# A change to a kernel

A Trainium2 kernel in raw Bass. Each change is traced through the code before it is run; then its result is given, and at the end why.

## The inputs

From the reference program:

~~~python
kernel_name = 'mk_adaln_ffn_d2_seqx_r4_1f9117'
~~~

The reference program's inputs, by name, type and shape:

~~~text
x: float32 [4, 512, 512]
fside_BxSxS_0: float32 [4, 512, 512]
cond_512: float32 [4, 128]
L0_cond_w: float32 [512]
L0_cond_u: float32 [512]
L0_ffn_gate_up_packed: int32 [2816, 64]
L0_ffn_gate_up_scales: float16 [4, 2816]
L0_ffn_down_packed: int32 [512, 176]
L0_ffn_down_scales: float16 [11, 512]
L1_cond_w: float32 [512]
L1_cond_u: float32 [512]
L1_ffn_ln_gamma: float32 [512]
L1_ffn_ln_beta: float32 [512]
L1_ffn_spline_bases: float32 [64, 8, 16]
L1_ffn_spline_slopes: float32 [64, 8, 16]
L1_ffn_output_scale: float32 [64]
~~~

## The kernel

This version passes the check below. Parts that the changes do not touch are left out, as marked.

~~~python
from contextlib import ExitStack
import concourse.bass as bass
import numpy as np
from concourse import mybir
B, T, C = 4, 512, 512
P = 128
CT = C // P
TC = T // P
NCH = B * TC
INNER = 1408
PAIRS = INNER // P
TD = 128
TILES, SLICE, GRID = 64, 8, 16
CLUSTERS = TILES // 8
FULL = 2
REST = PAIRS - 4 * FULL
BIG = float(2.0 ** 126)
SEED = float(0x7EF311C3)
E30 = float(np.exp(np.float64(30.0)))
SELECT_AT = 2
UNPACK = (2, 2, 1, 1, 1, 1, 1, 1, 1, 1, 0)
GATHER_AT = 3
IN_DRAM = (0, 1, 2, 3, 4, 5, 6, 7, 12, 13)
BY_ACT = (8, 9, 10, 11)
BY_DVE = (14, 15)
PLACES0 = (0, 2, 3, 4, 6, 8, 9, 10, 11, 12, 14)
PLACES = (-1, 2, 4, 5, 7, 8, 10, 11, 12, 13)
ROUND = float(2 ** 23)
SEED_E = 0.0506
# ... lines 30 to 33 left out
    quot, _ = np.polynomial.polynomial.polydiv(num, np.array([1.0, -1.0]))
# ... lines 35 to 38 left out
def build_program(nc, xT, kT, x, cond, w0, w1, u0, u1, gu_pack, gu_scale, dn_pack, dn_scale,
                  gamma, beta, bases, slopes, oscale, out):
    f32, f16, bf16 = mybir.dt.float32, mybir.dt.float16, mybir.dt.bfloat16
    i32, u16 = mybir.dt.int32, mybir.dt.uint16
    ALU, ACT, AX = mybir.AluOpType, mybir.ActivationFunctionType, mybir.AxisListType.X
# ... lines 44 to 54 left out
    with ctx:
        def sb(name, shape, dt):
            return ctx.enter_context(nc.sbuf_tensor(name, shape, dt))
        def sem(name):
            return ctx.enter_context(nc.semaphore(name))
        wg_hi = sb("wg_hi", [P, CT, 2 * INNER], f16)
        wg_lo = sb("wg_lo", [P, CT, 2 * INNER], bf16)
        wd_hi = sb("wd_hi", [P, PAIRS, C], f16)
        wd_lo = sb("wd_lo", [P, PAIRS, C], bf16)
# ... lines 64 to 72 left out
        E = sb("E", [P, T], f32)
        vs = sb("vs", [P, 2, T], f32)
        ekv = sb("ekv", [P, T], f32)
        EU = sb("EU", [P, 2, T], f32)
        F = sb("F", [P, 2, 2, T], f32)
        G = sb("G", [P, 2, 2, T], f32)
# ... lines 79 to 104 left out
        sc = sb("sc", [P, B], f32)
        half = sb("half", [P, 1], f32)
        stat = sb("stat", [P, 9, TC], f32)
        shq = sb("shq", [P, 3], i32)
        junk = sb("junk", [P, 2, C], bf16)
        ones = sb("ones", [TILES, P], bf16)
        iota16 = sb("iota16", [P, GRID], bf16)
# ... lines 112 to 117 left out
        lookr = sb("lookr", [TILES, 4], f32)
        look_part = sb("look_part", [TILES, 3, 4], bf16)
        z_w = z[:, TC:NCH, :].rearrange("p a b -> p (a b)")
        z_i, z_u = z_w.bitcast(i32), z_w.bitcast(u16)
        DN = (FULL + REST) * C
        gp_i = z_i[:, 0:2 * INNER]
        dp_i = z_i[:, 2 * INNER:2 * INNER + DN]
        PIECE, GP, NBUF = 1024, 4 * INNER, 3
        code = [z_u[:, o:o + PIECE] for o in (0, PIECE, 2 * PIECE + DN)]
        dn_u = z_u[:, 2 * PIECE:2 * PIECE + DN]
        dn_a = z_u[:, GP:GP + DN].bitcast(bf16)
        dn_b = z_u[:, GP + DN:GP + 2 * DN].bitcast(bf16)
        hh = h_hi[:, :, :].rearrange("p a b -> p (a b)")
        hl = h_lo[:, :, :].rearrange("p a b -> p (a b)")
        gu_u = hl[:, DN:DN + 2 * INNER].bitcast(u16)
        gu_a = hh[:, DN:DN + 2 * INNER].bitcast(bf16)
        gs_h = xf[:, :, :].rearrange("p a b -> p (a b)").bitcast(f16)[:, 0:2 * INNER]
        gu_b = gs_h.bitcast(bf16)
        ds_h = hh[:, 0:DN]
        KNOTS = SLICE * GRID
# ... lines 138 to 148 left out
        ps = ctx.enter_context(nc.psum_tensor("ps", [P, 8, 512], f32))
# ... lines 150 to 153 left out
        names = ("side_loaded_0 side_loaded_1 first_rows_loaded channels_loaded rows_loaded "
                 "gate_up_codes_loaded down_codes_loaded gate_up_scales_loaded down_scales_loaded "
                 "decay_inputs_loaded late_inputs_loaded spline_tables_loaded out_stored numbers_made "
                 "half_set scales_high scales_low weights_high weights_low cond_summed cond_tanh_ready "
                 "decay_scale_ready rate_exp_ready mixing_scales_ready shifts_set words_shifted "
                 "words_packed code_placed sign_carried value_masked slopes_summed slope_signs_ready "
                 "slope_diagonal_ready slope_signs_spread slope_signs_copied ranks_ready ranges_started "
                 "identity_ready side_capped exp_ready value_scaled exp_value_ready own_exp_ready "
                 "own_exp_scaled edge_set forward_scanned backward_scanned own_value_ready "
# ... lines 163 to 175 left out
        SSQ, RS, SUM, NMEAN, VAR, RSTD, VAREPS, SSQEPS, NBIAS = range(9)
        def rev(ap):
            return ap[:, ::-1]
        unpack = []
        for j in range(PAIRS):
            cols = slice(2 * P * j, 2 * P * (j + 1))
            unpack.append(([(gu_u[:, cols], 4 * m) for m in range(CT)], CT, 2 * P, (gu_a, gu_b, cols),
                           (wg_hi[:, :, cols], wg_lo[:, :, cols])))
        for i in range(FULL):
            for m in (0, 2):
                cols, tiles = slice(C * i, C * (i + 1)), slice(CT * i + m, CT * i + m + 2)
                unpack.append(([(dn_u[:, cols], 4 * m), (dn_u[:, cols], 4 * m + 4)], 2, C, (dn_a, dn_b, cols),
                               (wd_hi[:, tiles, :], wd_lo[:, tiles, :])))
        for t, n in ((0, 2), (2, 1)):
            cols = slice(C * (FULL + t), C * (FULL + t + n))
            tiles = slice(CT * FULL + t, CT * FULL + t + n)
            unpack.append(([(dn_u[:, C * (FULL + t + i):C * (FULL + t + i + 1)], 0) for i in range(n)], n, C,
                           (dn_a, dn_b, cols), (wd_hi[:, tiles, :], wd_lo[:, tiles, :])))
        done = 0
        for i, u in enumerate(unpack):
            done += u[1]
            unpack[i] = (*u, done)
        def value(i):
            return code[i % NBUF][:, 0:unpack[i][1] * unpack[i][2]].bitcast(f16).rearrange("p (m n) -> p m n", m=unpack[i][1])
        def factor(i, scales):
            _, nt, n, (_, _, cols), _, _ = unpack[i]
            if i >= PAIRS + 4:
                return scales[:, cols].rearrange("p (m n) -> p m n", m=nt)
            return scales[:, cols].unsqueeze(1).broadcast_to([P, nt, n])
        def unpack_with(j):
            return list(range(5, PAIRS + 6))[sum(UNPACK[:j]):sum(UNPACK[:j + 1])]
        places = [PLACES0] + [PLACES] * (B - 2) + [()]
# ... lines 208 to 221 left out
        def addend(i):
            return q1[:, i, :] if i < CT else Tg[:, i - CT, :]
        def chosen_bank(b):
            half_bank = ps[0:TILES, (5, 5, 6, 0)[b], :].bitcast(bf16)
            return half_bank[:, (b == 1) * TC * P:((b == 1) + 1) * TC * P]
        def table_bank(i):
            return (3, 4, 5, 6, 5, 6, 1, 2)[i]
        def ffn_bank(j, part):
            return ps[:, (2 * j + part) % FB, :]
        def y_bank(c):
            return ps[:, Y0 + c % YB, :]
        block = ctx.enter_context(nc.Block())
        @block.sync
        def _(sp):
            def load_k(n):
                b, m, _ = steps[first_of[n]]
                if n >= 2:
                    sp.wait_ge(s["own_exp_ready"], last_of[n - 2] + 1)
                    sp.wait_ge(s["value_scaled"], n - 1)
                    sp.wait_ge(s["side_capped"], n - 1)
                sp.dma_start(kbuf[:, n % 2, :], kT[m, :, b, :]).then_inc(s["side_loaded_%d" % (n % 2)], 16)
            def load_x(b):
                if b > 0:
                    sp.wait_ge(s["input_low"], 4 * b)
                sp.dma_start(xTb[:, :, :], xT[:, :, b, :].rearrange("m p t -> p m t")).then_inc(s["channels_loaded"], 16)
            load_k(0)
            for l, (wv, uv) in enumerate(((w0, u0), (w1, u1))):
                sp.dma_start(wl[:, l, :], wv).then_inc(s["decay_inputs_loaded"], 16)
                sp.dma_start(ul[:, l, :], uv).then_inc(s["decay_inputs_loaded"], 16)
            sp.dma_start(Tg[:, 1, :], cond.rearrange("(o b) t -> o (b t)", o=1).broadcast_to([P, B * TD])).then_inc(s["decay_inputs_loaded"], 16)
            sp.dma_start(gp_i, gu_pack).then_inc(s["gate_up_codes_loaded"], 16)
            sp.dma_start(gs_h, gu_scale).then_inc(s["gate_up_scales_loaded"], 16)
            load_k(1)
            load_x(0)
            sp.dma_start(dp_i, dn_pack).then_inc(s["down_codes_loaded"], 16)
            sp.dma_start(ds_h, dn_scale).then_inc(s["down_scales_loaded"], 16)
            sp.dma_start(Tg[0:TILES, 0, 0:SLICE * GRID], slopes.rearrange("t j g -> t (j g)")).then_inc(s["late_inputs_loaded"], 16)
            sp.dma_start(gam[:, :], gamma.rearrange("(o n) -> o n", o=1).broadcast_to([P, C])).then_inc(s["late_inputs_loaded"], 16)
            sp.dma_start(bet[:, :], beta.rearrange("(o n) -> o n", o=1).broadcast_to([P, C])).then_inc(s["late_inputs_loaded"], 16)
            sp.dma_start(z[:, 0:TC, :], x[0].rearrange("(c p) n -> p c n", p=P)).then_inc(s["first_rows_loaded"], 16)
            for n in range(2, 10):
# ... lines 263 to 292 left out
        def _(g):
# ... lines 294 to 313 left out
            def exponentials(n):
                g.wait_ge(s["exp_ready"], n + 1)
                g.wait_ge(s["value_scaled"], n + 1)
                if n > 0:
                    g.wait_ge(s["forward_scanned"], 2 * last_of[n - 1] + 2)
                g.tensor_tensor(ekv[:, :], E[:, :], vs[:, n % 2, :], ALU.mult).then_inc(s["exp_value_ready"], 1)
# ... lines 320 to 328 left out
            def slot(k):
                if k < len(steps) and fresh[k]:
                    exponentials(shares[k])
                seeded(k - 1)
            def split_base(b, ms=range(CT)):
                for m in ms:
                    g.wait_ge(s["input_high"], 4 * b + m + 1)
                    g.tensor_tensor(base_lo[:, m, :], xTb[:, m, :], base_hi[:, m, :], ALU.subtract).then_inc(s["input_low"], 1)
            def slope_signs():
                g.wait_ge(s["slope_signs_ready"], 1)
                g.affine_select(out=sgn[0:TILES, :].rearrange("p (t j) -> p t j", j=SLICE),
                                in_=ts[0:TILES, 1, 0:SLICE].unsqueeze(1).broadcast_to([TILES, TILES, SLICE]),
                                compare_op=ALU.is_equal, fill=0.0, base=0,
                                pattern=[[-1, TILES], [0, SLICE]], channel_multiplier=1).then_inc(s["slope_diagonal_ready"], 1)
            def low_product(i):
                _, nt, n, (_, sb_, cols), (_, lo), _ = unpack[i]
                g.wait_ge(s["value_masked"], i + 1)
                g.wait_ge(s["scales_low"], 1 if i < PAIRS else 2)
                g.tensor_tensor(lo, value(i), factor(i, sb_), ALU.mult).then_inc(s["weights_low"], 1)
            exponentials(0)
            for k in range(1, 7):
                slot(k)
                if k >= 2:
                    low_product(k - 2)
                if k == 3:
                    slope_signs()
                if k == 5:
                    split_base(0)
            def rows(t, first=True, second=True, scan=None, weigh=None):
                c, c1 = t % TC, (t - 1) % TC
                if second:
                    g.wait_ge(s["variance_ready"], t)
                    g.tensor_tensor(stat[:, RSTD, c1:c1 + 1], stat[:, VAREPS, c1:c1 + 1], half[:, :], ALU.pow).then_inc(s["variance_root"], 1)
                if first:
                    g.wait_ge(s["y_mean_square"], t + 1)
                    g.tensor_tensor(stat[:, RS, c:c + 1], stat[:, SSQEPS, c:c + 1], half[:, :], ALU.pow).then_inc(s["y_root"], 1)
                if scan is not None and fresh[scan]:
                    exponentials(shares[scan])
                if second:
                    g.wait_ge(s["normalised"], t)
                    g.tensor_tensor(xf[:, c1, :], xf[:, c1, :], gam[:, :], ALU.mult).then_inc(s["gamma_applied"], 1)
                if weigh is not None:
                    seeded(weigh)
                if first:
                    g.wait_ge(s["mixed_ready"], t + 1)
                    g.tensor_tensor(z[:, t, :], z[:, t, :], xf[:, c, :], ALU.add).then_inc(s["residual_added"], 1)
# ... lines 375 to 381 left out
            def mix(b, i):
                scan, weigh, _ = mixing(b, i)
                if scan is not None and fresh[scan] and i < PAIRS:
                    exponentials(shares[scan])
                if weigh is not None:
                    seeded(weigh)
# ... lines 388 to 416 left out
        def _(a):
            a.wait_ge(s["decay_inputs_loaded"], 16 * 5)
            a.activation(wl[:, :, :], wl[:, :, :], ACT.Exp).then_inc(s["rate_exp_ready"], 1)
            a.wait_ge(s["rate_exp_ready"], 1)
            a.activation(wl[:, :, :], wl[:, :, :], ACT.Exp, scale=-1.0).then_inc(s["rate_exp_ready"], 1)
            a.wait_ge(s["cond_summed"], 1)
            a.activation(tf[:, 1, :], tf[:, 0, :], ACT.Tanh, scale=0.5).then_inc(s["cond_tanh_ready"], 1)
            def compact(n, dst, src, waits):
                a.wait_ge(s["words_shifted"], waits)
                if n == 1:
                    a.wait_ge(s["words_packed"], 1)
                a.activation(dst, src.bitcast(u16)[:, ::2], ACT.Copy).then_inc(s["words_packed"], 1)
            def sign_carry(i):
                n = unpack[i][1] * unpack[i][2]
                a.wait_ge(s["code_placed"], unpack[i][5])
                a.activation(code[i % NBUF][:, 0:n], code[i % NBUF][:, 0:n], ACT.Copy, bias=float(0x7000)).then_inc(s["sign_carried"], 1)
            def exponentials(n):
                b, m, _ = steps[first_of[n]]
                a.wait_ge(s["side_capped"], n + 1)
                a.activation(E[:, :], E[:, :], ACT.Exp).then_inc(s["exp_ready"], 1)
                if n >= 2:
                    a.wait_ge(s["own_value_ready"], last_of[n - 2] + 1)
                    a.wait_ge(s["exp_value_ready"], n - 1)
                a.activation(vs[:, n % 2, :], kbuf[:, n % 2, :], ACT.Copy, scale=sc[:, b:b + 1]).then_inc(s["value_scaled"], 1)
            def own_exp(k):
                b, m, l = steps[k]
# ... lines 443 to 449 left out
            def seed(k):
                i = k % 2
                a.wait_ge(s["denominator_floored"], k + 1)
                a.activation(F[:, i, 0, :].bitcast(i32), G[:, i, 0, :].bitcast(i32), ACT.Copy, scale=-1.0, bias=SEED).then_inc(s["seed_ready"], 1)
# ... lines 454 to 462 left out
            def tanh_x(b, m):
                if m == 0:
                    a.wait_ge(s["channels_loaded"], 16 * (b + 1))
                a.activation(xTb[:, m, :], xTb[:, m, :], ACT.Tanh, scale=0.5).then_inc(s["gate_tanh_ready"], 1)
            def slot(k):
                if k >= 2:
                    squares(k - 2)
                if fresh[k]:
                    exponentials(shares[k])
                own_exp(k)
                if k >= 1:
                    seed(k - 1)
                if steps[k][2] == 0:
                    tanh_x(steps[k][0], steps[k][1])
            def split_base(b, ms=range(CT)):
                for m in ms:
                    a.wait_ge(s["input_ready"], 4 * b + m + 1)
                    if b > 0:
                        a.wait_ge(s["up_ready"], PAIRS * b)
                    a.activation(base_hi[:, m, :], xTb[:, m, :], ACT.Copy).then_inc(s["input_high"], 1)
            a.wait_ge(s["mixing_scales_ready"], 3)
            slot(0)
            compact(0, gu_u, gp_i, 1)
            a.wait_ge(s["gate_up_scales_loaded"], 16)
            a.activation(gu_a, gs_h, ACT.Copy, scale=4096.0).then_inc(s["scales_high"], 1)
            sign_carry(0)
            slot(1)
            for k in range(2, 7):
# ... lines 491 to 496 left out
                if steps[k][2] == 0:
                    tanh_x(steps[k][0], steps[k][1])
                if k == 2:
                    compact(1, dn_u, dp_i, 3)
                if k == 3:
                    a.wait_ge(s["words_packed"], 2)
                    a.wait_ge(s["down_scales_loaded"], 16)
                    a.activation(dn_a, ds_h, ACT.Copy, scale=16384.0).then_inc(s["scales_high"], 1)
                    a.wait_ge(s["slopes_summed"], 1)
                    a.activation(ts[0:TILES, 1, 0:SLICE], ts[0:TILES, 0, 0:SLICE], ACT.Sign).then_inc(s["slope_signs_ready"], 1)
                if k == 5:
                    split_base(0)
            def rows(t, first=True, second=True, third=True, mixes=(None, None, None)):
                c, c1, c2 = t % TC, (t - 1) % TC, (t - 2) % TC
                if second:
                    a.wait_ge(s["mean_ready"], t)
                    a.activation(junk[:, 1, :], xf[:, c1, :], ACT.Square, bias=stat[:, NMEAN, c1:c1 + 1],
                                 accum_out=stat[:, VAR, c1:c1 + 1]).then_inc(s["deviations_summed"], 1)
                    a.wait_ge(s["deviations_summed"], t)
                    a.activation(stat[:, VAREPS, c1:c1 + 1], stat[:, VAR, c1:c1 + 1], ACT.Copy, scale=1.0 / C, bias=1e-5).then_inc(s["variance_ready"], 1)
                if first:
                    a.wait_ge(s["y_ready"], t + 1)
                    a.activation(junk[:, 0, :], y_bank(c), ACT.Square, accum_out=stat[:, SSQ, c:c + 1]).then_inc(s["y_squares_summed"], 1)
                    a.wait_ge(s["y_squares_summed"], t + 1)
                    a.activation(stat[:, SSQEPS, c:c + 1], stat[:, SSQ, c:c + 1], ACT.Copy, scale=1.0 / C, bias=1e-6 / 64.0).then_inc(s["y_mean_square"], 1)
                if third:
                    a.wait_ge(s["beta_applied"], t - 1)
                    if t > 2:
                        a.wait_ge(s["tile_scores_ready"], t - 2)
                    a.activation(sgn[:, :], xf[:, c2, :], ACT.Sign).then_inc(s["signs_ready"], 1)
                if second:
                    a.wait_ge(s["variance_root"], t)
                    a.activation(stat[:, NBIAS, c1:c1 + 1], stat[:, NMEAN, c1:c1 + 1], ACT.Copy, scale=stat[:, RSTD, c1:c1 + 1]).then_inc(s["shift_ready"], 1)
                    a.wait_ge(s["shift_ready"], t)
                    a.wait_ge(s["residual_added"], t)
                    a.activation(xf[:, c1, :], xf[:, c1, :], ACT.Identity, scale=stat[:, RSTD, c1:c1 + 1],
                                 bias=stat[:, NBIAS, c1:c1 + 1]).then_inc(s["normalised"], 1)
                if first and mixes[1] is not None:
                    seed(mixes[1])
                if first and mixes[0] is not None and fresh[mixes[0]]:
                    exponentials(shares[mixes[0]])
                if first:
                    a.wait_ge(s["x1_ready"], t + 1)
                    a.activation(y_bank(c), z[:, t, :], ACT.Tanh, scale=0.5).then_inc(s["x1_tanh_ready"], 1)
                    if mixes[2] is not None:
                        squares(mixes[2])
                    a.wait_ge(s["mixed_ready"], t + 1)
                    a.activation(stat[:, NMEAN, c:c + 1], stat[:, SUM, c:c + 1], ACT.Copy, scale=-1.0 / C).then_inc(s["mean_ready"], 1)
# ... lines 545 to 566 left out
            def mix(b, i):
                scan, weigh, _ = mixing(b, i)
                if scan is not None:
                    if fresh[scan] and i < PAIRS:
                        exponentials(shares[scan])
                    own_exp(scan)
                if weigh is not None and i < PAIRS:
                    seed(weigh)
                if weigh is not None and steps[weigh][2] == 0:
                    tanh_x(*steps[weigh][:2])
# ... lines 577 to 641 left out
            def turn_chosen(b):
                pe.wait_ge(s["tile_chosen"], b + 1 + (b == B - 1))
                for c in range(TC):
                    nc.tensor.transpose(chosen_bank(b)[:, c * P:(c + 1) * P], onehot[:, TC * b + c, :], identh[:, :]).then_inc(s["chosen_turned"], 1)
# ... lines 646 to 734 left out
        def _(v):
            count = {}
            def await_step(sem, n):
                count[sem] = count.get(sem, 0) + n
                v.wait_ge(sem, count[sem])
            def link(ins, sem=s["chain_step"]):
                ins.then_inc(sem, 1)
                await_step(sem, 1)
            def code_bits(i):
                tiles, nt, n, _, _, _ = unpack[i]
                if i >= PAIRS:
                    v.wait_ge(s["words_packed"], 2)
                if i >= NBUF:
                    v.wait_ge(s["weights_low"], i - NBUF + 1)
                    v.wait_ge(s["weights_high"], i - NBUF + 1)
                for m, (src, shift) in enumerate(tiles):
                    left = 9 - shift
                    nc.vector.tensor_scalar(code[i % NBUF][:, m * n:(m + 1) * n], src, abs(left), 0x1E00,
                                            ALU.logical_shift_left if left > 0 else ALU.logical_shift_right,
                                            ALU.bitwise_and).then_inc(s["code_placed"], 1)
            def products(i):
                _, nt, n, (sa, _, _), (hi, _), _ = unpack[i]
                v.wait_ge(s["sign_carried"], i + 1)
                bits = code[i % NBUF][:, 0:nt * n]
                nc.vector.tensor_scalar(bits, bits, 0x8FFF, None, ALU.bitwise_and).then_inc(s["value_masked"], 1)
                v.wait_ge(s["value_masked"], i + 1)
                v.wait_ge(s["scales_low"], 1 if i < PAIRS else 2)
                nc.vector.tensor_tensor(hi, value(i), factor(i, sa), ALU.mult).then_inc(s["weights_high"], 1)
            def exponentials(n):
                v.wait_ge(s["side_loaded_%d" % (n % 2)], 16 * (n // 2 + 1))
                if n > 0:
                    v.wait_ge(s["exp_value_ready"], n)
                    v.wait_ge(s["forward_scanned"], 2 * last_of[n - 1] + 2)
                nc.vector.tensor_scalar(E[:, :], kbuf[:, n % 2, :], 30.0, None, ALU.min).then_inc(s["side_capped"], 1)
            def scans(k):
                b, m, l = steps[k]
                i = k % 2
                d = decay_ps[:, (l * CT + m) * B + b:(l * CT + m) * B + b + 1]
                v.wait_ge(s["exp_ready"], shares[k] + 1)
                if k >= 2:
                    v.wait_ge(s["quotient_ready"], k - 1)
                for dst, src in enumerate((E, ekv)):
                    if dst == 1:
                        v.wait_ge(s["exp_value_ready"], shares[k] + 1)
                    nc.vector.tensor_tensor_scan(F[:, i, dst, :], d.broadcast_to([P, T]), src[:, :], 0.0,
                                                 ALU.mult, ALU.add).then_inc(s["forward_scanned"], 1)
                v.wait_ge(s["forward_scanned"], 2 * k + 2)
                nc.vector.tensor_scalar(edge_ps.unsqueeze(2), F[:, i, :, T - 1:T], turn[:, l, m, b:b + 1], None,
                                        ALU.mult).then_inc(s["edge_set"], 1)
                v.wait_ge(s["edge_set"], k + 1)
                for dst in range(2):
                    nc.vector.tensor_tensor_scan(rev(G[:, i, dst, :]), d.broadcast_to([P, T]), rev(F[:, i, dst, :]),
                                                 edge_ps[:, dst:dst + 1], ALU.mult, ALU.add).then_inc(s["backward_scanned"], 1)
            def own_weight(k):
                b, m, l = steps[k]
                i = k % 2
                v.wait_ge(s["own_exp_scaled"], k + 1)
                v.wait_ge(s["backward_scanned"], 2 * k + 2)
                nc.vector.scalar_tensor_tensor(F[:, i, 1, :], own_ps, cap[:, l, m, b:b + 1], vs[:, shares[k] % 2, :],
                                               ALU.min, ALU.mult).then_inc(s["own_value_ready"], 1)
# ... lines 795 to 829 left out
            def weigh_and_divide(w, r):
                add_own(w)
                first_factor(r)
                floor_under(w)
                second_factor(r)
                gate_input(r)
            def slot(k):
                if fresh[k]:
                    exponentials(shares[k])
                if k >= 1:
                    own_weight(k - 1)
                weigh_and_divide(k - 1 if k >= 1 else None, k - 2 if k >= 2 else None)
                scans(k)
            v.wait_ge(s["numbers_made"], 1)
            nc.vector.tensor_scalar(shq[:, 1:2], shq[:, 0:1], 6, 4, ALU.logical_shift_right, ALU.logical_shift_left).then_inc(s["shifts_set"], 1)
            nc.vector.tensor_scalar(shq[:, 2:3], shq[:, 0:1], 4, 2, ALU.logical_shift_right, ALU.logical_shift_left).then_inc(s["shifts_set"], 1)
            v.wait_ge(s["decay_inputs_loaded"], 16 * 5)
            nc.vector.tensor_reduce(tf[:, 0, :], Tg[:, 1, :].rearrange("p (b t) -> p b t", b=B), axis=AX, op=ALU.add).then_inc(s["cond_summed"], 1)
            v.wait_ge(s["cond_tanh_ready"], 1)
            v.wait_ge(s["rate_exp_ready"], 2)
            nc.vector.tensor_scalar(tf[:, 2, :], tf[:, 1, :], 0.25, 0.75, ALU.mult, ALU.add).then_inc(s["decay_scale_ready"], 1)
            nc.vector.tensor_scalar(sc[:, :], tf[:, 1, :], 0.05, 0.45, ALU.mult, ALU.add).then_inc(s["mixing_scales_ready"], 1)
            v.wait_ge(s["decay_scale_ready"], 1)
            flat = [t[:, :, :, :].rearrange("p l m b -> p (l m b)") for t in (decay, kappa, cap, floor)]
            link(nc.vector.tensor_tensor(decay[:, :, :, :].rearrange("p l m b -> p (l m) b"),
# ... lines 855 to 860 left out
            link(nc.vector.tensor_tensor(turn[:, :, :, :].rearrange("p l m b -> p (l m b)"), decay_ps, flat[1], ALU.mult))
            nc.vector.tensor_scalar(flat[2], flat[1], E30, None, ALU.mult).then_inc(s["mixing_scales_ready"], 1)
            nc.vector.tensor_scalar(flat[3], flat[1], 1e-8, None, ALU.mult).then_inc(s["mixing_scales_ready"], 1)
            v.wait_ge(s["mixing_scales_ready"], 3)
            slot(0)
            v.wait_ge(s["shifts_set"], 2)
            v.wait_ge(s["gate_up_codes_loaded"], 16)
            nc.vector.tensor_scalar(gp_i, gp_i, shq[:, 1:2], None, ALU.logical_shift_right).then_inc(s["words_shifted"], 1)
            exponentials(1)
            own_weight(0)
            v.wait_ge(s["words_packed"], 1)
            code_bits(0)
            weigh_and_divide(0, None)
            scans(1)
            v.wait_ge(s["gate_up_scales_loaded"], 16)
            v.wait_ge(s["scales_high"], 1)
            nc.vector.scalar_tensor_tensor(gu_b, gs_h, 4096.0, gu_a, ALU.mult, ALU.subtract).then_inc(s["scales_low"], 1)
            v.wait_ge(s["down_codes_loaded"], 16)
            nc.vector.tensor_scalar(dp_i[:, 0:FULL * C], dp_i[:, 0:FULL * C], shq[:, 1:2], None, ALU.logical_shift_right).then_inc(s["words_shifted"], 1)
            nc.vector.tensor_scalar(dp_i[:, FULL * C:], dp_i[:, FULL * C:], shq[:, 2:3], None, ALU.logical_shift_right).then_inc(s["words_shifted"], 1)
            for k in range(2, 7):
                if fresh[k]:
                    exponentials(shares[k])
                code_bits(k - 1)
                own_weight(k - 1)
                products(k - 2)
                weigh_and_divide(k - 1, k - 2)
                scans(k)
                if k == 3:
                    v.wait_ge(s["late_inputs_loaded"], 16 * 3)
                    nc.vector.tensor_reduce(ts[0:TILES, 0, 0:SLICE], Tg[0:TILES, 0, 0:SLICE * GRID].rearrange("p (j g) -> p j g", g=GRID),
                                            axis=AX, op=ALU.add).then_inc(s["slopes_summed"], 1)
                if k == 4:
                    v.wait_ge(s["slope_signs_spread"], 1)
                    nc.vector.tensor_copy(sig[:, :], ps[:, TR0, :]).then_inc(s["slope_signs_copied"], 1)
                if k == 5:
                    v.wait_ge(s["scales_high"], 2)
                    nc.vector.scalar_tensor_tensor(dn_b, ds_h, 16384.0, dn_a, ALU.mult, ALU.subtract).then_inc(s["scales_low"], 1)
            def rows(t, first=True, second=True, third=True, mixes=(None, None, None), start=None):
                c, c1, c2 = t % TC, (t - 1) % TC, (t - 2) % TC
                scan, w, r = mixes
                if third:
                    v.wait_ge(s["gamma_applied"], t - 1)
                    nc.vector.tensor_tensor(xf[:, c2, :], xf[:, c2, :], bet[:, :], ALU.add).then_inc(s["beta_applied"], 1)
                if start:
                    start()
                if scan is not None and fresh[scan] and w is not None:
                    own_weight(w)
                add_own(w)
                if third:
                    v.wait_ge(s["signs_ready"], t - 1)
                    nc.vector.tensor_tensor(sgn[:, :], sgn[:, :], sig[:, :], ALU.mult).then_inc(s["signs_matched"], 1)
                floor_under(w)
                if first:
                    v.wait_ge(s["y_root"], t + 1)
                    v.wait_ge(s["first_rows_loaded" if t < TC else "rows_loaded"], 16 if t < TC else 16 * (B - 1))
                    nc.vector.scalar_tensor_tensor(z[:, t, :], y_bank(c), stat[:, RS, c:c + 1], z[:, t, :],
                                                   ALU.mult, ALU.add).then_inc(s["x1_ready"], 1)
                if third:
                    v.wait_ge(s["signs_matched"], t - 1)
                    nc.vector.tensor_reduce(ts[:, c2, :], sgn[:, :].rearrange("p (t j) -> p t j", j=SLICE), axis=AX, op=ALU.add).then_inc(s["tile_scores_ready"], 1)
                if not first:
                    first_factor(r)
                if first:
                    v.wait_ge(s["x1_tanh_ready"], t + 1)
                    v.wait_ge(s["quotient_rows"], t + 1)
                    nc.vector.scalar_tensor_tensor(xf[:, c, :], y_bank(c), 1.0, xf[:, c, :], ALU.add, ALU.mult,
                                                   accum_out=stat[:, SUM, c:c + 1]).then_inc(s["mixed_ready"], 1)
                    first_factor(r)
                second_factor(r)
                gate_input(r)
                if scan is not None:
                    scans(scan)
# ... lines 934 to 974 left out
            def mix(b, i):
                scan, weighs, divides = mixing(b, i)
                if weighs is not None and scan is not None and fresh[scan]:
                    own_weight(weighs)
                weigh_and_divide(weighs, divides)
                if scan is not None:
                    scans(scan)
# ... lines 982 to 987 left out
            def three_parts(full, rest, parts, sem):
                src = full
                for i in range(3):
                    nc.vector.tensor_copy(parts[:, i, :], src).then_inc(sem, 1)
                    if i < 2:
                        await_step(sem, 1)
                        link(nc.vector.tensor_tensor(rest, src, parts[:, i, :], ALU.subtract))
                        src = rest
            v.wait_ge(s["ranks_ready"], 2)
            v.wait_ge(s["ranges_started"], 1)
            for b in range(B):
                mix_first(b, -1)
                mix(b, -1)
                for j in range(PAIRS):
# ... lines 1002 to 1018 left out
                        three_parts(tab, tab_rest, tab_part, s["tables_in_parts"])
                    if b == 0:
                        for i in unpack_with(j):
                            if i + 1 < len(unpack):
                                code_bits(i + 1)
                            products(i)
                    if b == 0 or j >= 2:
                        mix(b, j)
# ... lines 1027 to 1092 left out
            for i, c in enumerate(BY_DVE):
                v.wait_ge(s["dve_product_ready"], i + 1)
                nc.vector.tensor_tensor(z[:, c, :], z[:, c, :], addend(len(BY_ACT) + i), ALU.add).then_inc(s["dve_finished"], 1)
def kernel(x, fside_BxSxS_0, cond_512, L0_cond_w, L0_cond_u, L0_ffn_gate_up_packed, L0_ffn_gate_up_scales,
           L0_ffn_down_packed, L0_ffn_down_scales, L1_cond_w, L1_cond_u, L1_ffn_ln_gamma, L1_ffn_ln_beta,
# ... lines 1098 to 1101 left out
    q, r = p // 64, p % 64
    chan = np.stack([8 * r + 4 * q + m for m in range(CT)], 1)
    inner = [512 * (j // 4) + 8 * r + 4 * q + j % 4 for j in range(4 * FULL)]
    inner += [8 * (64 * FULL + 16 * t + p % 16) + p // 16 for t in range(REST)]
    order = np.concatenate([np.concatenate([i, i + INNER]) for i in inner])
    x = np.asarray(x)
    side = np.asarray(fside_BxSxS_0)
    gp = np.asarray(L0_ffn_gate_up_packed)
    gs = np.asarray(L0_ffn_gate_up_scales)
    dp = np.asarray(L0_ffn_down_packed)
    ds = np.asarray(L0_ffn_down_scales)
    xc = x.transpose(2, 0, 1)
    kc = side.transpose(2, 0, 1)
    arrays = {
# ... lines 1116 to 1118 left out
        "cond": np.asarray(cond_512),
        "w0": np.asarray(L0_cond_w)[chan], "w1": np.asarray(L1_cond_w)[chan],
        "u0": np.asarray(L0_cond_u)[chan], "u1": np.asarray(L1_cond_u)[chan],
        "gu_pack": gp[order].T[r],
        "gu_scale": gs[:, order][r // 16],
        "dn_pack": np.concatenate([dp.T[64 * b + r] for b in range(FULL)]
                                  + [dp.T[64 * FULL + 16 * t + p % 16] for t in range(REST)], 1),
        "dn_scale": np.concatenate([ds[4 * b + r // 16] for b in range(FULL)]
                                   + [ds[4 * FULL + t + 0 * p] for t in range(REST)], 1),
        "gamma": np.asarray(L1_ffn_ln_gamma), "beta": np.asarray(L1_ffn_ln_beta),
        "bases": np.asarray(L1_ffn_spline_bases), "slopes": np.asarray(L1_ffn_spline_slopes),
        "oscale": np.asarray(L1_ffn_output_scale),
# ... lines 1131 to 1133 left out
    for name, a in arrays.items():
        a = np.ascontiguousarray(a)
        feed[f"in_{name}"] = a
        args.append(nc.dram_tensor(f"in_{name}", a.shape, mybir.dt.from_np(a.dtype), kind="ExternalInput").ap())
    args.append(nc.dram_tensor("out_0", (B, T, C), mybir.dt.float32, kind="ExternalOutput").ap())
# ... lines 1139 to 1142 left out
~~~

## The check

Each version is built for the chip and then run in the instruction-level simulator with its race detector on. The run must end, and the outputs must be finite and agree with the reference within bounds. A version can fail by a data race, a semaphore race, a deadlock, NaN or inf, wrong values, a read of memory that it has not written, or a refusal by the build. The simulator fills memory that was never written with NaN and refuses most reads of bytes that still belong to an earlier tile. The race detector takes semaphore waits and drains, with what follows from them, as order. Queue order serves between TensorE's matmuls and transposes, except in the row-tile case below; on another engine it does not order a compute instruction's write after an earlier compute instruction's read, whatever the distance. It also counts as data races, when nothing orders them, two engines on one PSUM bank and 32-partition quadrant, reads included; two matmuls from different row tiles of one tiling mode into one bank and quadrant; and two Pool instructions in which different Q7 cores both read or both write the same 16 partitions, the cores being counted from each operand's start partition. A wait on an engine's compute instruction covers its earlier compute instructions. Most reads of SBUF or PSUM bytes last written under another tensor's name are refused, padding included.

## Change 1, to the kernel above

~~~diff
--- before.py
+++ after.py
@@ -14,6 +14,7 @@
 CLUSTERS = TILES // 8
 FULL = 2
 REST = PAIRS - 4 * FULL
+WHOLE = 32 * REST
 BIG = float(2.0 ** 126)
 SEED = float(0x7EF311C3)
 E30 = float(np.exp(np.float64(30.0)))
@@ -105,7 +106,7 @@
         sc = sb("sc", [P, B], f32)
         half = sb("half", [P, 1], f32)
         stat = sb("stat", [P, 9, TC], f32)
-        shq = sb("shq", [P, 3], i32)
+        shq = sb("shq", [P, 1], i32)
         junk = sb("junk", [P, 2, C], bf16)
         ones = sb("ones", [TILES, P], bf16)
         iota16 = sb("iota16", [P, GRID], bf16)
@@ -118,15 +119,11 @@
         lookr = sb("lookr", [TILES, 4], f32)
         look_part = sb("look_part", [TILES, 3, 4], bf16)
         z_w = z[:, TC:NCH, :].rearrange("p a b -> p (a b)")
-        z_i, z_u = z_w.bitcast(i32), z_w.bitcast(u16)
+        z_u = z_w.bitcast(u16)
         DN = (FULL + REST) * C
-        gp_i = z_i[:, 0:2 * INNER]
-        dp_i = z_i[:, 2 * INNER:2 * INNER + DN]
-        PIECE, GP, NBUF = 1024, 4 * INNER, 3
-        code = [z_u[:, o:o + PIECE] for o in (0, PIECE, 2 * PIECE + DN)]
-        dn_u = z_u[:, 2 * PIECE:2 * PIECE + DN]
-        dn_a = z_u[:, GP:GP + DN].bitcast(bf16)
-        dn_b = z_u[:, GP + DN:GP + 2 * DN].bitcast(bf16)
+        dn_u = z_u[:, 0:DN]
+        dn_a = z_u[:, DN:2 * DN].bitcast(bf16)
+        dn_b = z_u[:, 2 * DN:3 * DN].bitcast(bf16)
         hh = h_hi[:, :, :].rearrange("p a b -> p (a b)")
         hl = h_lo[:, :, :].rearrange("p a b -> p (a b)")
         gu_u = hl[:, DN:DN + 2 * INNER].bitcast(u16)
@@ -155,8 +152,8 @@
                  "gate_up_codes_loaded down_codes_loaded gate_up_scales_loaded down_scales_loaded "
                  "decay_inputs_loaded late_inputs_loaded spline_tables_loaded out_stored numbers_made "
                  "half_set scales_high scales_low weights_high weights_low cond_summed cond_tanh_ready "
-                 "decay_scale_ready rate_exp_ready mixing_scales_ready shifts_set words_shifted "
-                 "words_packed code_placed sign_carried value_masked slopes_summed slope_signs_ready "
+                 "decay_scale_ready rate_exp_ready mixing_scales_ready scales_raised "
+                 "code_placed sign_carried value_masked slopes_summed slope_signs_ready "
                  "slope_diagonal_ready slope_signs_spread slope_signs_copied ranks_ready ranges_started "
                  "identity_ready side_capped exp_ready value_scaled exp_value_ready own_exp_ready "
                  "own_exp_scaled edge_set forward_scanned backward_scanned own_value_ready "
@@ -179,29 +176,25 @@
         unpack = []
         for j in range(PAIRS):
             cols = slice(2 * P * j, 2 * P * (j + 1))
-            unpack.append(([(gu_u[:, cols], 4 * m) for m in range(CT)], CT, 2 * P, (gu_a, gu_b, cols),
-                           (wg_hi[:, :, cols], wg_lo[:, :, cols])))
+            unpack.append((CT, (gu_a, gu_b, cols), (wg_hi[:, :, cols], wg_lo[:, :, cols])))
         for i in range(FULL):
             for m in (0, 2):
                 cols, tiles = slice(C * i, C * (i + 1)), slice(CT * i + m, CT * i + m + 2)
-                unpack.append(([(dn_u[:, cols], 4 * m), (dn_u[:, cols], 4 * m + 4)], 2, C, (dn_a, dn_b, cols),
-                               (wd_hi[:, tiles, :], wd_lo[:, tiles, :])))
+                unpack.append((2, (dn_a, dn_b, cols), (wd_hi[:, tiles, :], wd_lo[:, tiles, :])))
         for t, n in ((0, 2), (2, 1)):
             cols = slice(C * (FULL + t), C * (FULL + t + n))
             tiles = slice(CT * FULL + t, CT * FULL + t + n)
-            unpack.append(([(dn_u[:, C * (FULL + t + i):C * (FULL + t + i + 1)], 0) for i in range(n)], n, C,
-                           (dn_a, dn_b, cols), (wd_hi[:, tiles, :], wd_lo[:, tiles, :])))
-        done = 0
-        for i, u in enumerate(unpack):
-            done += u[1]
-            unpack[i] = (*u, done)
+            unpack.append((n, (dn_a, dn_b, cols), (wd_hi[:, tiles, :], wd_lo[:, tiles, :])))
+        CODES_GU, CODES_DN = CT, CT + REST + 1
+        def bits(i):
+            return unpack[i][2][1].bitcast(u16)
         def value(i):
-            return code[i % NBUF][:, 0:unpack[i][1] * unpack[i][2]].bitcast(f16).rearrange("p (m n) -> p m n", m=unpack[i][1])
+            return unpack[i][2][1].bitcast(f16)
         def factor(i, scales):
-            _, nt, n, (_, _, cols), _, _ = unpack[i]
+            nt, (_, _, cols), _ = unpack[i]
             if i >= PAIRS + 4:
                 return scales[:, cols].rearrange("p (m n) -> p m n", m=nt)
-            return scales[:, cols].unsqueeze(1).broadcast_to([P, nt, n])
+            return scales[:, cols].unsqueeze(1).broadcast_to([P, nt, cols.stop - cols.start])
         def unpack_with(j):
             return list(range(5, PAIRS + 6))[sum(UNPACK[:j]):sum(UNPACK[:j + 1])]
         places = [PLACES0] + [PLACES] * (B - 2) + [()]
@@ -249,11 +242,11 @@
                 sp.dma_start(wl[:, l, :], wv).then_inc(s["decay_inputs_loaded"], 16)
                 sp.dma_start(ul[:, l, :], uv).then_inc(s["decay_inputs_loaded"], 16)
             sp.dma_start(Tg[:, 1, :], cond.rearrange("(o b) t -> o (b t)", o=1).broadcast_to([P, B * TD])).then_inc(s["decay_inputs_loaded"], 16)
-            sp.dma_start(gp_i, gu_pack).then_inc(s["gate_up_codes_loaded"], 16)
+            sp.dma_start(gu_u, gu_pack).then_inc(s["gate_up_codes_loaded"], 16)
             sp.dma_start(gs_h, gu_scale).then_inc(s["gate_up_scales_loaded"], 16)
             load_k(1)
             load_x(0)
-            sp.dma_start(dp_i, dn_pack).then_inc(s["down_codes_loaded"], 16)
+            sp.dma_start(dn_u, dn_pack).then_inc(s["down_codes_loaded"], 16)
             sp.dma_start(ds_h, dn_scale).then_inc(s["down_scales_loaded"], 16)
             sp.dma_start(Tg[0:TILES, 0, 0:SLICE * GRID], slopes.rearrange("t j g -> t (j g)")).then_inc(s["late_inputs_loaded"], 16)
             sp.dma_start(gam[:, :], gamma.rearrange("(o n) -> o n", o=1).broadcast_to([P, C])).then_inc(s["late_inputs_loaded"], 16)
@@ -341,15 +334,20 @@
                                 compare_op=ALU.is_equal, fill=0.0, base=0,
                                 pattern=[[-1, TILES], [0, SLICE]], channel_multiplier=1).then_inc(s["slope_diagonal_ready"], 1)
             def low_product(i):
-                _, nt, n, (_, sb_, cols), (_, lo), _ = unpack[i]
-                g.wait_ge(s["value_masked"], i + 1)
+                _, (_, scales, _), (_, lo) = unpack[i]
+                g.wait_ge(s["weights_high"], i + 1)
                 g.wait_ge(s["scales_low"], 1 if i < PAIRS else 2)
-                g.tensor_tensor(lo, value(i), factor(i, sb_), ALU.mult).then_inc(s["weights_low"], 1)
+                g.tensor_tensor(lo, value(i), factor(i, scales), ALU.mult).then_inc(s["weights_low"], 1)
             exponentials(0)
+            g.wait_ge(s["scales_high"], 1)
+            g.tensor_tensor(gu_b, gs_h, gu_a, ALU.subtract).then_inc(s["scales_low"], 1)
             for k in range(1, 7):
                 slot(k)
                 if k >= 2:
                     low_product(k - 2)
+                if k == 2:
+                    g.wait_ge(s["scales_high"], 2)
+                    g.tensor_tensor(dn_b, ds_h, dn_a, ALU.subtract).then_inc(s["scales_low"], 1)
                 if k == 3:
                     slope_signs()
                 if k == 5:
@@ -421,15 +419,14 @@
             a.activation(wl[:, :, :], wl[:, :, :], ACT.Exp, scale=-1.0).then_inc(s["rate_exp_ready"], 1)
             a.wait_ge(s["cond_summed"], 1)
             a.activation(tf[:, 1, :], tf[:, 0, :], ACT.Tanh, scale=0.5).then_inc(s["cond_tanh_ready"], 1)
-            def compact(n, dst, src, waits):
-                a.wait_ge(s["words_shifted"], waits)
-                if n == 1:
-                    a.wait_ge(s["words_packed"], 1)
-                a.activation(dst, src.bitcast(u16)[:, ::2], ACT.Copy).then_inc(s["words_packed"], 1)
+            def scale_parts(n, scales, high, factor):
+                a.wait_ge(s[("gate_up_scales_loaded", "down_scales_loaded")[n]], 16)
+                a.activation(scales, scales, ACT.Copy, scale=factor).then_inc(s["scales_raised"], 1)
+                a.wait_ge(s["scales_raised"], n + 1)
+                a.activation(high, scales, ACT.Copy).then_inc(s["scales_high"], 1)
             def sign_carry(i):
-                n = unpack[i][1] * unpack[i][2]
-                a.wait_ge(s["code_placed"], unpack[i][5])
-                a.activation(code[i % NBUF][:, 0:n], code[i % NBUF][:, 0:n], ACT.Copy, bias=float(0x7000)).then_inc(s["sign_carried"], 1)
+                a.wait_ge(s["code_placed"], CODES_GU if i < PAIRS else CODES_GU + CODES_DN)
+                a.activation(bits(i), bits(i), ACT.Copy, bias=float(0x7000)).then_inc(s["sign_carried"], 1)
             def exponentials(n):
                 b, m, _ = steps[first_of[n]]
                 a.wait_ge(s["side_capped"], n + 1)
@@ -482,9 +479,7 @@
                     a.activation(base_hi[:, m, :], xTb[:, m, :], ACT.Copy).then_inc(s["input_high"], 1)
             a.wait_ge(s["mixing_scales_ready"], 3)
             slot(0)
-            compact(0, gu_u, gp_i, 1)
-            a.wait_ge(s["gate_up_scales_loaded"], 16)
-            a.activation(gu_a, gs_h, ACT.Copy, scale=4096.0).then_inc(s["scales_high"], 1)
+            scale_parts(0, gs_h, gu_a, 4096.0)
             sign_carry(0)
             slot(1)
             for k in range(2, 7):
@@ -497,11 +492,8 @@
                 if steps[k][2] == 0:
                     tanh_x(steps[k][0], steps[k][1])
                 if k == 2:
-                    compact(1, dn_u, dp_i, 3)
+                    scale_parts(1, ds_h, dn_a, 16384.0)
                 if k == 3:
-                    a.wait_ge(s["words_packed"], 2)
-                    a.wait_ge(s["down_scales_loaded"], 16)
-                    a.activation(dn_a, ds_h, ACT.Copy, scale=16384.0).then_inc(s["scales_high"], 1)
                     a.wait_ge(s["slopes_summed"], 1)
                     a.activation(ts[0:TILES, 1, 0:SLICE], ts[0:TILES, 0, 0:SLICE], ACT.Sign).then_inc(s["slope_signs_ready"], 1)
                 if k == 5:
@@ -740,26 +732,31 @@
             def link(ins, sem=s["chain_step"]):
                 ins.then_inc(sem, 1)
                 await_step(sem, 1)
-            def code_bits(i):
-                tiles, nt, n, _, _, _ = unpack[i]
-                if i >= PAIRS:
-                    v.wait_ge(s["words_packed"], 2)
-                if i >= NBUF:
-                    v.wait_ge(s["weights_low"], i - NBUF + 1)
-                    v.wait_ge(s["weights_high"], i - NBUF + 1)
-                for m, (src, shift) in enumerate(tiles):
-                    left = 9 - shift
-                    nc.vector.tensor_scalar(code[i % NBUF][:, m * n:(m + 1) * n], src, abs(left), 0x1E00,
-                                            ALU.logical_shift_left if left > 0 else ALU.logical_shift_right,
-                                            ALU.bitwise_and).then_inc(s["code_placed"], 1)
+            def code_bits(dst, src, m):
+                left = 9 - 4 * m
+                nc.vector.tensor_scalar(dst.bitcast(u16), src, abs(left), 0x1E00,
+                                        ALU.logical_shift_left if left > 0 else ALU.logical_shift_right,
+                                        ALU.bitwise_and).then_inc(s["code_placed"], 1)
+            def gate_up_codes():
+                v.wait_ge(s["gate_up_codes_loaded"], 16)
+                for m in range(CT):
+                    code_bits(wg_lo[:, m, :], gu_u, m)
+            def down_codes():
+                v.wait_ge(s["down_codes_loaded"], 16)
+                full = wd_lo[:, 0:CT * FULL, :].rearrange("p (i m) n -> p i m n", m=CT)
+                for m in range(CT):
+                    code_bits(full[:, :, m, :], dn_u[:, 0:FULL * C].rearrange("p (i n) -> p i n", i=FULL), m)
+                rest = dn_u[:, FULL * C:].rearrange("p (t n) -> p t n", t=REST)
+                for t in range(REST):
+                    code_bits(wd_lo[0:WHOLE, CT * FULL + t, :], rest[0:WHOLE, t, :], t)
+                code_bits(wd_lo[WHOLE:P, CT * FULL:PAIRS, :], rest[WHOLE:P, :, :], REST)
             def products(i):
-                _, nt, n, (sa, _, _), (hi, _), _ = unpack[i]
+                _, (scales, _, _), (hi, _) = unpack[i]
                 v.wait_ge(s["sign_carried"], i + 1)
-                bits = code[i % NBUF][:, 0:nt * n]
-                nc.vector.tensor_scalar(bits, bits, 0x8FFF, None, ALU.bitwise_and).then_inc(s["value_masked"], 1)
+                nc.vector.tensor_scalar(bits(i), bits(i), 0x8FFF, None, ALU.bitwise_and).then_inc(s["value_masked"], 1)
                 v.wait_ge(s["value_masked"], i + 1)
-                v.wait_ge(s["scales_low"], 1 if i < PAIRS else 2)
-                nc.vector.tensor_tensor(hi, value(i), factor(i, sa), ALU.mult).then_inc(s["weights_high"], 1)
+                v.wait_ge(s["scales_high"], 1 if i < PAIRS else 2)
+                nc.vector.tensor_tensor(hi, value(i), factor(i, scales), ALU.mult).then_inc(s["weights_high"], 1)
             def exponentials(n):
                 v.wait_ge(s["side_loaded_%d" % (n % 2)], 16 * (n // 2 + 1))
                 if n > 0:
@@ -840,9 +837,6 @@
                     own_weight(k - 1)
                 weigh_and_divide(k - 1 if k >= 1 else None, k - 2 if k >= 2 else None)
                 scans(k)
-            v.wait_ge(s["numbers_made"], 1)
-            nc.vector.tensor_scalar(shq[:, 1:2], shq[:, 0:1], 6, 4, ALU.logical_shift_right, ALU.logical_shift_left).then_inc(s["shifts_set"], 1)
-            nc.vector.tensor_scalar(shq[:, 2:3], shq[:, 0:1], 4, 2, ALU.logical_shift_right, ALU.logical_shift_left).then_inc(s["shifts_set"], 1)
             v.wait_ge(s["decay_inputs_loaded"], 16 * 5)
             nc.vector.tensor_reduce(tf[:, 0, :], Tg[:, 1, :].rearrange("p (b t) -> p b t", b=B), axis=AX, op=ALU.add).then_inc(s["cond_summed"], 1)
             v.wait_ge(s["cond_tanh_ready"], 1)
@@ -863,25 +857,15 @@
             nc.vector.tensor_scalar(flat[3], flat[1], 1e-8, None, ALU.mult).then_inc(s["mixing_scales_ready"], 1)
             v.wait_ge(s["mixing_scales_ready"], 3)
             slot(0)
-            v.wait_ge(s["shifts_set"], 2)
-            v.wait_ge(s["gate_up_codes_loaded"], 16)
-            nc.vector.tensor_scalar(gp_i, gp_i, shq[:, 1:2], None, ALU.logical_shift_right).then_inc(s["words_shifted"], 1)
+            gate_up_codes()
             exponentials(1)
             own_weight(0)
-            v.wait_ge(s["words_packed"], 1)
-            code_bits(0)
             weigh_and_divide(0, None)
             scans(1)
-            v.wait_ge(s["gate_up_scales_loaded"], 16)
-            v.wait_ge(s["scales_high"], 1)
-            nc.vector.scalar_tensor_tensor(gu_b, gs_h, 4096.0, gu_a, ALU.mult, ALU.subtract).then_inc(s["scales_low"], 1)
-            v.wait_ge(s["down_codes_loaded"], 16)
-            nc.vector.tensor_scalar(dp_i[:, 0:FULL * C], dp_i[:, 0:FULL * C], shq[:, 1:2], None, ALU.logical_shift_right).then_inc(s["words_shifted"], 1)
-            nc.vector.tensor_scalar(dp_i[:, FULL * C:], dp_i[:, FULL * C:], shq[:, 2:3], None, ALU.logical_shift_right).then_inc(s["words_shifted"], 1)
+            down_codes()
             for k in range(2, 7):
                 if fresh[k]:
                     exponentials(shares[k])
-                code_bits(k - 1)
                 own_weight(k - 1)
                 products(k - 2)
                 weigh_and_divide(k - 1, k - 2)
@@ -893,9 +877,6 @@
                 if k == 4:
                     v.wait_ge(s["slope_signs_spread"], 1)
                     nc.vector.tensor_copy(sig[:, :], ps[:, TR0, :]).then_inc(s["slope_signs_copied"], 1)
-                if k == 5:
-                    v.wait_ge(s["scales_high"], 2)
-                    nc.vector.scalar_tensor_tensor(dn_b, ds_h, 16384.0, dn_a, ALU.mult, ALU.subtract).then_inc(s["scales_low"], 1)
             def rows(t, first=True, second=True, third=True, mixes=(None, None, None), start=None):
                 c, c1, c2 = t % TC, (t - 1) % TC, (t - 2) % TC
                 scan, w, r = mixes
@@ -1019,8 +1000,6 @@
                         three_parts(tab, tab_rest, tab_part, s["tables_in_parts"])
                     if b == 0:
                         for i in unpack_with(j):
-                            if i + 1 < len(unpack):
-                                code_bits(i + 1)
                             products(i)
                     if b == 0 or j >= 2:
                         mix(b, j)
@@ -1102,13 +1081,14 @@
     q, r = p // 64, p % 64
     chan = np.stack([8 * r + 4 * q + m for m in range(CT)], 1)
     inner = [512 * (j // 4) + 8 * r + 4 * q + j % 4 for j in range(4 * FULL)]
-    inner += [8 * (64 * FULL + 16 * t + p % 16) + p // 16 for t in range(REST)]
+    h = [np.where(p < WHOLE, p, 32 * t + p - WHOLE) for t in range(REST)]
+    inner += [4 * (128 * FULL + h[t]) + np.where(p < WHOLE, t, REST) for t in range(REST)]
     order = np.concatenate([np.concatenate([i, i + INNER]) for i in inner])
     x = np.asarray(x)
     side = np.asarray(fside_BxSxS_0)
-    gp = np.asarray(L0_ffn_gate_up_packed)
+    gp = np.asarray(L0_ffn_gate_up_packed).view(np.uint16)
     gs = np.asarray(L0_ffn_gate_up_scales)
-    dp = np.asarray(L0_ffn_down_packed)
+    dp = np.asarray(L0_ffn_down_packed).view(np.uint16)
     ds = np.asarray(L0_ffn_down_scales)
     xc = x.transpose(2, 0, 1)
     kc = side.transpose(2, 0, 1)
@@ -1119,12 +1099,12 @@
         "cond": np.asarray(cond_512),
         "w0": np.asarray(L0_cond_w)[chan], "w1": np.asarray(L1_cond_w)[chan],
         "u0": np.asarray(L0_cond_u)[chan], "u1": np.asarray(L1_cond_u)[chan],
-        "gu_pack": gp[order].T[r],
+        "gu_pack": gp[order].T[2 * r + q],
         "gu_scale": gs[:, order][r // 16],
-        "dn_pack": np.concatenate([dp.T[64 * b + r] for b in range(FULL)]
-                                  + [dp.T[64 * FULL + 16 * t + p % 16] for t in range(REST)], 1),
+        "dn_pack": np.concatenate([dp.T[128 * b + 2 * r + q] for b in range(FULL)]
+                                  + [dp.T[128 * FULL + h[t]] for t in range(REST)], 1),
         "dn_scale": np.concatenate([ds[4 * b + r // 16] for b in range(FULL)]
-                                   + [ds[4 * FULL + t + 0 * p] for t in range(REST)], 1),
+                                   + [ds[4 * FULL + h[t] // 32] for t in range(REST)], 1),
         "gamma": np.asarray(L1_ffn_ln_gamma), "beta": np.asarray(L1_ffn_ln_beta),
         "bases": np.asarray(L1_ffn_spline_bases), "slopes": np.asarray(L1_ffn_spline_slopes),
         "oscale": np.asarray(L1_ffn_output_scale),
~~~

### Trace

1. Hunks in order.
- `WHOLE = 32 * REST`: REST = 11 - 8 = 3, so WHOLE = 96.
- `shq` shrinks to [P, 1].
- z views: `gp_i`, `dp_i` and the `code` ring go; `dn_u`, `dn_a`, `dn_b` move to u16 offsets 0, 2560, 5120 (DN = 5·512 = 2560).
- Semaphores: `shifts_set`, `words_shifted`, `words_packed` go; `scales_raised` comes.
- `unpack` tuples become (nt, scales, outputs); `bits` and `value` now view the low weight tensors.
- SP: packed codes go straight to `gu_u` and `dn_u`.
- Pool: `low_product` waits `weights_high`; Pool makes `gu_b` and `dn_b`.
- ACT: `scale_parts` replaces `compact`; `sign_carry` waits CODES_GU = 4 or 4 + 8 = 12.
- DVE: bulk `gate_up_codes` and `down_codes`; ring waits and shift instructions go.
- Host: packed words viewed as u16, order of the REST tiles changed.

2. Does the host order match the nibbles? Channels are 8r + 4q + m; a u16 holds four of them, so its index is 2r + q and its nibble m. `gp[order].T[2 * r + q]` agrees. For full down tiles, 512b + 8r + 4q + j%4 gives u16 index 128b + 2r + q, nibble j%4, as loaded. For the rest, p < 96 has h = p and nibble t, channel 4(256 + p) + t; p ≥ 96 has h = 32t + p - 96 and nibble 3. The largest h is 95, so index 351, and 1408/4 = 352 entries exist. Channels 1024 to 1407 are each named once: nibbles 0 to 2 by three tiles, nibble 3 by the last 32 partitions. The scale row (1024 + 4h)/128 = 8 + h//32 equals `4 * FULL + h[t] // 32`. The mapping agrees.

3. Do the shifts place the nibble right? `left = 9 - 4 * m` gives 9, 5, 1, -3; the mask 0x1E00 keeps bits 9 to 12 in each case. For m = 3, bits 12–15 shifted right by 3 land at 9–12. The partitions 96 to 127 use m = REST = 3, as step 2 needs. Adding 0x7000 carries bit 12 into bit 15; 0x8FFF clears the rest. Values are the former ones.

4. Are all low-weight bytes written before `sign_carry` reads them? `wg_lo[:, m, :]` for m = 0..3 covers it all, 4 increments. `full[:, :, m, :]` covers tiles 0 to 7, 4 increments. The rest covers tiles 8 to 10 on partitions 0–95 with 3 and on 96–127 with 1. The total is 8 = CODES_DN. Source and destination shapes are [P, 2816], [P, 2, 512], [96, 512] and [32, 3, 512], and both sides of the last start at partition 96. The views belong to the same tensors, so no name changes. ACT's wait of 4 or 12 cannot pass early, since only DVE increments `code_placed`.

5. Can the in-place chain race? For one i: ACT rewrites `bits(i)`, increments `sign_carried`; DVE waits i + 1, masks in place, waits `value_masked`, reads `value(i)` for `hi`, increments `weights_high`. Pool then waits `g.wait_ge(s["weights_high"], i + 1)` and overwrites the same bytes with `lo`. So the overwrite follows DVE's read. For i = 0, 8 and 16 the slices are disjoint from other i. Shapes: i = 0 is [P, 4, 256] against a broadcast [P, 4, 256]; i = 11 is [P, 2, 512]; i = 15 has two tiles and i = 16 one, and `factor` rearranges their scales by nt. The product reads each element at the address it later writes, with equal width.

6. The scales. ACT waits for the DMA, multiplies in place in f16, waits `scales_raised`, then rounds to bf16 and raises `scales_high`. Pool waits 1, then writes `gu_b` over `gs_h`, element for element; ACT's read precedes by that wait. Multiplication by 4096 or 16384 is by a power of two; overflow would need scales of 16 or 4. The input distribution is not printed, but quantised weight scales of that size would be odd, so the residual is the former one. Pool's operands are all SBUF, the low product waits `scales_low`, and DVE's high product needs only `scales_high`. No operand is in PSUM, which the Trainium skill's GPSIMD page forbids to Pool.

7. Deadlock at the start? Pool does `exponentials(0)`, then waits for ACT's `scale_parts(0)`, which comes after ACT's `slot(0)` and a DMA with no blocking predecessor. DVE finishes `scans(0)` from `exp_ready` 1 and `exp_value_ready` 1, the latter already issued by Pool, then places 4 codes on a DMA wait alone. ACT's `sign_carry(0)` passes; `slot(1)` needs `side_capped` 2, which DVE issues next. At k = 2 Pool does `exponentials(2)` and `seeded(1)`, then `low_product(0)`, for which DVE's `products(0)` lies before `scans(2)`. Pool then waits `scales_high` 2, given by ACT at the end of its k = 2. ACT's hidden lines 491–496 precede it; the visible chain needs nothing that Pool issues only after this wait. A cycle is not found.

8. Which waits vanished? First `numbers_made` on DVE: DVE no longer reads `shq`, and its `exp_value_ready` wait in `scans(0)` covers Pool's earlier setup anyway.
Second, the ring waits on `weights_high` and `weights_low` in `code_bits`. They may have ordered later rewrites of the scratch. `gu_a` lies in h_hi tiles 5 to 10, and `products(0..10)` read it. UNPACK sums give products 5,6 at j = 0, 7,8 at j = 1, 9 at j = 2, 10 at j = 3, 11 at j = 4. Does a write of h tile 5 at j = 5 still have a wait? `v.wait_ge(s["value_masked"], i + 1)` for i = 11 is a wait on DVE's own later instruction and covers `products(10)`. That holds for a write by DVE; a writer on another engine would follow via hidden lines.

9. `ds_h` lies in h_hi tiles 0 to 4; its last reader is now Pool at k = 2. DVE's later `exp_value_ready` waits in `scans(3)` cover that Pool instruction, and Pool had waited ACT's second `scales_high`. ACT gets the same through `exponentials(n)` with `exp_value_ready`. `gu_u` is read last in DVE's startup, and self-waits follow, `forward_scanned` among them.

10. `gu_b` in xf is read by Pool up to `low_product(10)`, and `dn_b` in z up to `low_product(16)`. The writers' waits (SP lines 263–292, q1_rows, gather) are left out. Pool was already the last reader there, and `weights_low` now also implies `weights_high`; a hidden wait on it covers more than before. Whether an xf writer depended on the removed ring chain instead cannot be read here, so this stays the open risk. A z row load before the last product would be refused by the same hidden wait.

11. DMA shapes: `gu_pack` is [128, 2816] u16 into a [P, 2816] u16 view; `dn_pack` is 5·512 = 2560 wide into `dn_u`. Both views lie inside their tensors: 3·2560 = 7680 of 12288 u16 in z. No cast arises on the SP queue.

12. Weighing: no fault was found. The riskiest new access is Pool's in-place `lo` over `value(i)`, closed by `g.wait_ge(s["weights_high"], i + 1)`. The residue is a hidden rewrite of xf or h that leaned on the removed ring waits. The forecast is that the version passes.

Verdict before the run: it passes the check (chance of passing: 77 in 100).

### Result

The version passed the check. It also gave the right result on a Trainium2 chip.

## Why change 1 passed

A near version deadlocked:

~~~text
DeadlockException: Deadlock detected!
simulate(): machine quiescent with 34 timeline(s) still parked — deadlock:
  core 0 I-1047: parked on SemWait { wait: SyncWait { sync_type: semaphore, id: 125, ant_name: Some("code_placed"), wait_mode: sem_ge_imm, wait_value: Some(16), wait_reg: None }, receive_overhead_ns: 8 }
  core 0 I-104: parked on SemWait { wait: SyncWait { sync_type: semaphore, id: 140, ant_name: Some("own_exp_ready"), wait_mode: sem_ge_imm, wait_value: Some(10), wait_reg: None }, receive_overhead_ns: 0 }
[cut]
~~~

From that version to this one:

~~~diff
--- before.py
+++ after.py
@@ -186,5 +186,5 @@
             tiles = slice(CT * FULL + t, CT * FULL + t + n)
             unpack.append((n, (dn_a, dn_b, cols), (wd_hi[:, tiles, :], wd_lo[:, tiles, :])))
-        CODES_GU, CODES_DN = CT, 2 * CT + REST + 1
+        CODES_GU, CODES_DN = CT, CT + REST + 1
         def bits(i):
             return unpack[i][2][1].bitcast(u16)
~~~

The place most easily broken is the count that lets ACT start on the down codes. `sign_carry` waits for `CODES_GU if i < PAIRS else CODES_GU + CODES_DN` on `code_placed`, and no printed line except `code_bits` raises it.

`gate_up_codes` calls it CT = 4 times. `down_codes` calls it 4 times for the full tiles, REST = 3 times for partitions 0 to 95 and once for 96 to 127, which makes 8. `CODES_DN = CT + REST + 1` is 8, so the wait is for 12, which is reached exactly when every down code stands in `wd_lo`.

The near version had `2 * CT + REST + 1` = 12 and so waited for 16. Its message shows I-1047 parked on `code_placed` at 16: only 12 increments exist, so that wait can never be met. I-1047 is likely ACT's first down `sign_carry`. I-104, parked on `own_exp_ready` at 10, is likely an SP `load_k` stalled behind it. The rule comes from the code and the message: a wait above the sum of all increments never ends.

After the count, the in-place chain holds. ACT, then DVE, then Pool rewrite one slice, joined by `sign_carried`, `value_masked` and `g.wait_ge(s["weights_high"], i + 1)`.

The trace in hindsight. The forecast was right. Step 4 decided it: it added 4 + 3 + 1 = 8 and matched `CODES_DN`, so the waits are for 4 and 12; step 5 closed the in-place overwrite.



Some claims rest on left-out lines. Step 7's `exponentials(2)` and step 9's cover by "`exp_value_ready` waits in `scans(3)`" depend on the unprinted `fresh` and `shares`. Steps 8 to 10 lean on unseen writers of xf, h and z, and step 8 on the unseen writer behind `numbers_made`. The pass settles for the simulator the open doubt of step 10 about waits lost with the ring; the separate chip run gave the right result.

To carry over. When many small producing instructions are merged into bulk ones, recount every increment that the new loops make and compare the total with each wait constant on that semaphore. A constant above the total deadlocks.
